# A change to a kernel

A Trainium2 kernel in Tile for eight cores. Each change is traced through the code before it is run; then its result is given, and at the end why.

## The inputs

From the reference program:

~~~python
kernel_name = 'mk_macaron_d1_jaxref_r8_2fffa6'
~~~

The reference program's inputs, by name, type and shape, before any split over the cores:

~~~text
L0_attn_hidden_states: bfloat16 [8, 256, 512]
L0_attn_Wq: bfloat16 [4096, 512]
L0_attn_Wk: bfloat16 [1024, 512]
L0_attn_Wv: bfloat16 [1024, 512]
L0_attn_Wo: bfloat16 [512, 4096]
L0_ffn_router_w: bfloat16 [512, 16]
L0_ffn_router_b: bfloat16 [16]
L0_ffn_router_bias: bfloat16 [16]
L0_ffn_ew1: bfloat16 [16, 512, 128]
L0_ffn_eb1: bfloat16 [16, 128]
L0_ffn_ew2: bfloat16 [16, 512, 128]
L0_ffn_eb2: bfloat16 [16, 128]
L0_ffn_ew3: bfloat16 [16, 128, 512]
L0_ffn_eb3: bfloat16 [16, 512]
L0_ffn_sw1: bfloat16 [512, 256]
L0_ffn_sb1: bfloat16 [256]
L0_ffn_sw2: bfloat16 [512, 256]
L0_ffn_sb2: bfloat16 [256]
L0_ffn_sw3: bfloat16 [256, 512]
L0_ffn_sb3: bfloat16 [512]
~~~

## The kernel

This version passes the check below.

~~~python
import numpy as np
import ml_dtypes
import concourse.tile as tile
import concourse.bass as bass
from concourse import mybir
from concourse.kernels.custom_comms.operand import get_peer_info
from concourse.libnrt import PhysicalAddress, logical_to_physical_core_id
BF = mybir.dt.bfloat16
F32 = mybir.dt.float32
U32 = mybir.dt.uint32
I32 = mybir.dt.int32
ACTF = mybir.ActivationFunctionType
ALU = mybir.AluOpType
AX = mybir.AxisListType
ET = mybir.EngineType
S, E, H, KV, D = 256, 512, 32, 8, 128
NE, INTER, SI = 16, 128, 256
WARM0, WARM2, WARM3 = 31, 26, 8
NS = 5
SCALE = 1.0 / float(np.sqrt(D))
NEG = -1e30
WHY = "an index that max_index found in a row of 16"
WHYN = "a count of 16 flags"
def input_shard_spec():
    return {"L0_attn_hidden_states": (("core_a", "core_b", "hbm"), None, None)}
def kernel(tc, ins, outs):
    nc = tc.nc
    out = outs[0]
    x_in = ins["L0_attn_hidden_states"]
    def I(k):
        h = ins["L0_ffn_" + k]
        return h[tuple(slice(None) for _ in h.shape)]
    Wq, Wk, Wv, Wo = (ins["L0_attn_W" + c] for c in "qkvo")
    inv = 1.0 / (10000.0 ** (np.arange(0, D, 2, dtype=np.float32) / D))
    ang = np.arange(S, dtype=np.float32)[None, :] * inv[:, None]
    ang = np.concatenate([ang, ang], 0)
    sgn = np.concatenate([np.ones((64, 1)), -np.ones((64, 1))], 0)
    tabs = np.stack([np.cos(ang), np.sin(ang) * sgn], 1).astype(ml_dtypes.bfloat16)
    tabs_d = nc.inline_tensor(tabs, name="rope_tabs")
    ii = np.arange(128)
    mA = np.where(ii[None, :] >= ii[:, None], 0.0, NEG)
    mB = np.where(ii[None, :] <= ii[:, None], 0.0, NEG)
    eye = np.eye(128)
    io = np.concatenate([np.tile(np.arange(16)[None], (128, 1)), np.arange(128)[:, None], np.full((128, 1), -0.5)], 1)
    cst = np.concatenate([eye, np.ones((128, 16)), 2 * eye, io, 0.5 * eye, 4 * eye], 1).astype(ml_dtypes.bfloat16)
    cst_d = nc.inline_tensor(cst, name="cst_tab")
    msk = np.concatenate([np.tile(mA, 4), np.tile(mB, 4)], 1).astype(ml_dtypes.bfloat16)
    msk_d = nc.inline_tensor(msk, name="msk_tab")
    with (
        tc.sbuf_pool(name="w", bufs=1) as W,
        tc.sbuf_pool(name="a", bufs=1) as A,
        tc.sbuf_pool(name="t", bufs=2) as T,
        tc.psum_pool(name="ps", bufs=4) as PS,
        tc.psum_pool(name="tp", bufs=2) as PT,
        tc.psum_pool(name="acc", bufs=2) as PA,
    ):
        zero = W.tile([128, 128], BF, name="zero")
        nc.vector.memset(zero[:], 0.0)
        tiny = W.tile([128, 1], F32, name="tiny")
        nc.scalar.activation(tiny[:], zero[:, 0:1], ACTF.Exp)
        x = [A.tile([128, E], BF, name=f"x{t}") for t in range(2)]
        for t in range(2):
            nc.sync.dma_start(x[t][:], x_in[0, t * 128:(t + 1) * 128, :])
        cs = W.tile([128, 546], BF, name="cs")
        nc.sync.dma_start(cs[:], cst_d[:])
        ident, ones, ident2, identh, ident4 = cs[:, 0:128], cs[:, 128:144], cs[:, 144:272], cs[:, 290:418], cs[:, 418:546]
        rw = W.tile([128, 4, NE], BF, name="rw")
        nc.sync.dma_start(rw[:], I("router_w").rearrange("(p c) e -> p c e", c=4))
        rbb = W.tile([128, 2, NE], BF, name="rbb")
        nc.sync.dma_start(rbb[:, 0, :], I("router_b")[None, :].broadcast_to([128, NE]))
        nc.sync.dma_start(rbb[:, 1, :], I("router_bias")[None, :].broadcast_to([128, NE]))
        iot = W.tile([128, 18], F32, name="iot")
        nc.gpsimd.tensor_copy(iot[:], cs[:, 272:290])
        iota, iotap = iot[:, 0:16], iot[0:16, 16:17]
        mhalf_t = W.tile([128, 1], F32, name="mhalf")
        nc.vector.memset(mhalf_t[:], -0.5)
        mhalf = mhalf_t[:]
        sb = W.tile([2, 2, 128], BF, name="sb")
        nc.gpsimd.dma_start(sb[:, 0, :], I("sb1").rearrange("(a b) -> a b", b=128))
        nc.gpsimd.dma_start(sb[:, 1, :], I("sb2").rearrange("(a b) -> a b", b=128))
        sw1 = W.tile([128, 4, SI], BF, name="sw1")
        sw2 = W.tile([128, 4, SI], BF, name="sw2")
        sw3 = W.tile([128, 2, E], BF, name="sw3")
        nc.sync.dma_start(sw1[:], I("sw1").rearrange("(p c) i -> p c i", c=4))
        nc.sync.dma_start(sw2[:], I("sw2").rearrange("(p c) i -> p c i", c=4))
        nc.sync.dma_start(sw3[:], I("sw3").rearrange("(k p) e -> p k e", p=128))
        eb = W.tile([16, 2, 128], BF, name="eb")
        nc.sync.dma_start(eb[:, 0, :], I("eb1"))
        nc.sync.dma_start(eb[:, 1, :], I("eb2"))
        b3 = W.tile([17, E], BF, name="b3")
        nc.sync.dma_start(b3[0:16, :], I("eb3"))
        nc.sync.dma_start(b3[16:17, :], I("sb3")[None, :])
        b3x2 = W.tile([17, E], BF, name="b3x2")
        msk_t = W.tile([128, 1024], BF, name="msk")
        mask = [msk_t[:, 0:512], msk_t[:, 512:1024]]
        tabs_t = W.tile([128, 2, S], BF, name="tabs")
        big = W.tile([128, 3, NE, E], BF, name="big")
        bigf = big[:].rearrange("p a b c -> p (a b c)")
        WvT = bigf[:, 0:4096].rearrange("p (c n) -> p c n", c=4)
        WkT = bigf[:, 4096:8192].rearrange("p (c n) -> p c n", c=4)
        WqT = [bigf[:, 8192 + 2048 * g:8192 + 2048 * (g + 1)].rearrange("p (c n) -> p c n", c=4) for g in range(KV)]
        WoT = W.tile([128, KV, 4, E], BF, name="WoT")
        nc.sync.dma_start_transpose(WvT, Wv[:, :])
        def load_attn_weights():
            nc.sync.dma_start_transpose(WkT, Wk[:, :])
            for g in range(KV + 4):
                if g < KV:
                    nc.sync.dma_start_transpose(WqT[g], Wq[g * 512:(g + 1) * 512, :])
                if g == 0:
                    nc.sync.dma_start(tabs_t[:], tabs_d[:])
                    nc.sync.dma_start(msk_t[:], msk_d[:])
                if g >= 4:
                    nc.sync.dma_start_transpose(WoT[:, g - 4], Wo[:, (g - 4) * 512:(g - 3) * 512])
        aside = []
        def psum(shape, dt, name):
            return PT.tile(shape, dt, name=name, tag="tp") if aside else PS.tile(shape, dt, name=name, tag="ps")
        def warm(n):
            wp = psum([128, 128], F32, "warm")
            for _ in range(n):
                nc.tensor.matmul(wp[:], lhsT=zero[:], rhs=zero[:], start=True, stop=True)
        warm(WARM0)
        sbT = W.tile([128, 4], F32, name="sbT")
        sbh = W.tile([128, 2], F32, name="sbh")
        def shared_bias():
            sb_ps = psum([128, 4], F32, "sb_ps")
            for j in range(2):
                nc.tensor.matmul(sb_ps[:, 2 * j:2 * j + 2], lhsT=sb[:, j, :], rhs=ident[0:2, 0:2], start=True, stop=True)
            return sb_ps
        def keep_shared_bias(sb_ps):
            nc.vector.tensor_copy(sbT[:], sb_ps[:])
            nc.vector.tensor_scalar(sbh[:], sb_ps[:, 0:2], 0.5, None, ALU.mult)
        def layernorm_steps(src, strided, dst, eps=1e-5, copy=None, on_act=False):
            st = T.tile([128, 6], F32, name="st")
            nc.vector.bn_stats(st[:], src)
            if copy is not None:
                nc.scalar.copy(copy, src)
                src = copy
            yield
            mv = T.tile([128, 2], F32, name="mv")
            nc.vector.bn_aggr(mv[:], st[:])
            ve = T.tile([128, 1], F32, name="ve")
            nc.vector.tensor_scalar(ve[:], mv[:, 1:2], eps, None, ALU.add)
            yield
            rstd = T.tile([128, 1], F32, name="rstd")
            nc.gpsimd.tensor_tensor(rstd[:], ve[:], mhalf, ALU.pow)
            yield
            xn = T.tile([128, E], BF, name="xn")
            nc.vector.tensor_scalar(xn[:], src, mv[:, 0:1], rstd[:], ALU.subtract, ALU.mult)
            yield
            tp = psum([128, 4, 128], BF, "tpx")
            for c in range(4):
                src_c = xn[:].rearrange("p (q c) -> p c q", c=4)[:, c, :] if strided else xn[:, c * 128:(c + 1) * 128]
                nc.tensor.transpose(tp[:, c, :], src_c, ident)
            yield
            (nc.scalar.copy if on_act else nc.vector.tensor_copy)(dst, tp[:])
            yield
        class FFN:
            def __init__(self, srcs, tag, resident, copies=None, steps=False):
                self.steps = self.route(srcs, tag, resident, copies or [None] * len(srcs))
                self.hs = [[] for _ in srcs]
                self.inner = False
                self.acc = [None] * len(srcs)
                if not steps:
                    for _ in self.steps:
                        pass
            def route(self, srcs, tag, resident, copies):
                self.nt, self.tag, self.resident = nt, _, _ = len(srcs), tag, resident
                self.n = n = 128 * nt
                self.xT = A.tile([128, 4, n], BF, name="xT_" + tag)
                self.gT = A.tile([17, n], BF, name="gT_" + tag)
                gate = A.tile([128, nt, 17], BF, name="gate_" + tag)
                nc.gpsimd.memset(gate[:, :, 16:17], 1.0)
                early = tag != "f20"
                if early:
                    rT = W.tile([128, 4, n], BF, name="rT" + str(nt), tag="slx")
                    rstd = T.tile([128, nt], F32, name="rstd_r" + str(nt), bufs=1)
                    xcs = []
                    yield from self.centre(srcs, xcs, rstd, rT)
                else:
                    rT = self.xT
                    for mark in layernorm_steps(srcs[0], True, self.xT[:], copy=copies[0]):
                        yield mark
                lg = psum([128, nt, NE], F32, "lg")
                for t in range(nt):
                    for c in range(4):
                        nc.tensor.matmul(lg[:, t, :], lhsT=rT[:, c, t * 128:(t + 1) * 128], rhs=rw[:, c, :],
                                         start=(c == 0), stop=(c == 3))
                yield "logits"
                l = T.tile([128, nt, NE], F32, name="l" + str(nt), bufs=1)
                if early:
                    for t in range(nt):
                        nc.vector.scalar_tensor_tensor(l[:, t, :], lg[:, t, :], rstd[:, t:t + 1], rbb[:, 0, :], ALU.mult, ALU.add)
                else:
                    nc.vector.tensor_tensor(l[:], lg[:], rbb[:, 0:1, :].broadcast_to([128, nt, NE]), ALU.add)
                nm = T.tile([128, nt], F32, name="nm" + str(nt))
                nc.vector.tensor_reduce(nm[:], l[:], axis=AX.X, op=ALU.max, negate=True)
                yield "maxed"
                ex = T.tile([128, nt, NE], F32, name="ex" + str(nt), bufs=1)
                sm = T.tile([128, nt], F32, name="sm" + str(nt))
                for t in range(nt):
                    nc.scalar.activation(ex[:, t, :], l[:, t, :], ACTF.Exp, bias=nm[:, t:t + 1], accum_out=sm[:, t:t + 1])
                yield
                tps = []
                if early:
                    for t in range(nt):
                        xn = T.tile([128, E], BF, name="xn")
                        nc.vector.tensor_scalar(xn[:], xcs[t][:], rstd[:, t:t + 1], None, ALU.mult)
                        tp = self.turn(xn)
                        tps.append(tp)
                    yield "normal"
                rs = T.tile([128, nt], F32, name="rs" + str(nt))
                nc.vector.reciprocal(rs[:], sm[:])
                sc = T.tile([128, nt, NE], F32, name="sc" + str(nt), bufs=1)
                m8 = T.tile([128, nt, 8], F32, name="m8" + str(nt), bufs=1)
                i8 = T.tile([128, nt, 8], U32, name="i8" + str(nt), bufs=1)
                for t in range(nt):
                    nc.vector.scalar_tensor_tensor(sc[:, t, :], ex[:, t, :], rs[:, t:t + 1], rbb[:, 1, :], ALU.mult, ALU.add)
                for t in range(nt):
                    nc.vector.max(m8[:, t, :], sc[:, t, :])
                for t in range(nt):
                    nc.vector.max_index(i8[:, t, :], m8[:, t, :], sc[:, t, :])
                for t, tp in enumerate(tps):
                    (nc.scalar.copy if nt == 2 else nc.vector.tensor_copy)(self.xT[:, :, t * 128:(t + 1) * 128], tp[:])
                oh = T.tile([128, nt, 2, NE], BF, name="oh" + str(nt), bufs=1)
                nc.vector.tensor_tensor(oh[:], iota[:, None, None, :].broadcast_to([128, nt, 2, NE]),
                                        i8[:, :, 0:2, None].broadcast_to([128, nt, 2, NE]), ALU.is_equal)
                nz = T.tile([128, nt, NE], BF, name="nz" + str(nt), bufs=1)
                nc.vector.tensor_tensor(nz[:], oh[:, :, 0, :], oh[:, :, 1, :], ALU.add)
                yield
                cn = psum([16, NE], F32, "cn")
                for t in range(nt):
                    nc.tensor.matmul(cn[:], lhsT=ones, rhs=nz[:, t, :], start=(t == 0), stop=(t == nt - 1))
                gab = T.tile([128, nt, 2, NE], F32, name="gab" + str(nt), bufs=1)
                nc.vector.tensor_tensor(gab[:], oh[:], m8[:, :, 0:2, None].broadcast_to([128, nt, 2, NE]), ALU.mult)
                nc.vector.tensor_tensor(gate[:, :, 0:16], gab[:, :, 0, :], gab[:, :, 1, :], ALU.add)
                def gate_rows():
                    gps = psum([17, n], BF, "gps")
                    for t in range(nt):
                        nc.tensor.transpose(gps[:, t * 128:(t + 1) * 128], gate[:, t, :], ident)
                    return gps
                if tag == "f21":
                    gps = gate_rows()
                yield "counted"
                self.key = key = A.tile([16, NE], F32, name="key_" + tag)
                nc.vector.scalar_tensor_tensor(key[:], cn[:], 32.0, iota[0:16, :], ALU.mult, ALU.add)
                self.ixlo = A.tile([16, 8], U32, name="ixlo_" + tag)
                self.idx = A.tile([16, 16], U32, name="idx_" + tag)
                self.k8 = k8 = A.tile([16, 8], F32, name="k8_" + tag)
                nc.vector.max(k8[:], key[:])
                self.regs = {}
                self.nf = T.tile([16, NE], F32, name="nf")
                nact = T.tile([16, 1], F32, name="nact")
                nc.vector.tensor_scalar(self.nf[:], key[:], 31.5, 0.0, ALU.is_gt, ALU.add, accum_out=nact[:])
                nc.vector.max_index(self.ixlo[:], k8[:], key[:])
                self.ni = A.tile([16, 1], I32, name="ni_" + tag)
                nc.vector.tensor_copy(self.ni[:], nact[:])
                self.P = A.tile([16, 16], BF, name="P_" + tag)
                nc.vector.tensor_scalar(self.P[:, 0:8], self.ixlo[:], iotap, None, ALU.is_equal)
                yield "ranked"
                if tag != "f21":
                    gps = gate_rows()
                self.G = A.tile([128, NE, n], BF, name="G_" + tag, tag={"f1": "qT", "f20": "G", "f21": "kT"}[tag])
                yield
                bps = self.bias_rows(0)
                nc.vector.tensor_copy(self.gT[:], gps[:])
                yield
                self.bT = A.tile([128, 2, 16], F32, name="bT_" + tag)
                self.bh = A.tile([128, 16], F32, name="bh_" + tag)
                self.keep_biases(0, bps)
                self.w = {}
            def turn(self, xn):
                tp = psum([128, 4, 128], BF, "tpx")
                for c in range(4):
                    nc.tensor.transpose(tp[:, c, :], xn[:].rearrange("p (q c) -> p c q", c=4)[:, c, :], ident)
                return tp
            def centre(self, srcs, xcs, rstd, rT):
                st, mv, ve = ([T.tile([128, k], F32, name=nm) for _ in srcs] for nm, k in (("st", 6), ("mv", 2), ("ve", 1)))
                xcs += [T.tile([128, E], BF, name="xc", tag="raw", bufs=5) for _ in srcs]
                nc.vector.bn_stats(st[0][:], srcs[0])
                yield "stats"
                nc.vector.bn_aggr(mv[0][:], st[0][:])
                nc.vector.tensor_scalar(xcs[0][:], srcs[0], mv[0][:, 0:1], None, ALU.subtract)
                nc.vector.tensor_scalar(ve[0][:], mv[0][:, 1:2], 1e-5, None, ALU.add)
                nc.gpsimd.tensor_tensor(rstd[:, 0:1], ve[0][:], mhalf, ALU.pow)
                yield "mean"
                tps = [self.turn(xcs[0])]
                if len(srcs) == 2:
                    sm = T.tile([128, 1], F32, name="xsum")
                    nc.scalar.activation(xcs[1][:], srcs[1], ACTF.Copy, accum_out=sm[:])
                    nmean = T.tile([128, 1], F32, name="nmean")
                    nc.scalar.activation(nmean[:], sm[:], ACTF.Copy, scale=-1.0 / E)
                    nc.scalar.activation(xcs[1][:], srcs[1], ACTF.Identity, bias=nmean[:])
                    tps.append(self.turn(xcs[1]))
                    nc.vector.bn_stats(st[1][:], srcs[1])
                yield "centred"
                nc.vector.tensor_copy(rT[:, :, 0:128], tps[0][:])
                if len(srcs) == 2:
                    nc.vector.bn_aggr(mv[1][:], st[1][:])
                    nc.vector.tensor_scalar(ve[1][:], mv[1][:, 1:2], 1e-5, None, ALU.add)
                    nc.gpsimd.tensor_tensor(rstd[:, 1:2], ve[1][:], mhalf, ALU.pow)
                    nc.vector.tensor_copy(rT[:, :, 128:256], tps[1][:])
                yield "evacuated"
            def bias_rows(self, s0):
                bps = psum([128, 2, 8], F32, "bps")
                for j in range(2):
                    nc.tensor.matmul(bps[:, j, :], lhsT=eb[:, j, :], rhs=self.P[:, s0:s0 + 8], start=True, stop=True)
                return bps
            def keep_biases(self, s0, bps):
                nc.vector.tensor_copy(self.bT[:, :, s0:s0 + 8], bps[:])
                nc.vector.tensor_scalar(self.bh[:, s0:s0 + 8], bps[:, 0, :], 0.5, None, ALU.mult)
            def rank_rest(self):
                key2 = T.tile([16, NE], F32, name="key2")
                nc.vector.match_replace(key2[:], self.k8[:], self.key[:], -1.0)
                k8b = T.tile([16, 8], F32, name="k8b")
                nc.vector.max(k8b[:], key2[:])
                nc.vector.max_index(self.idx[:, 8:16], k8b[:], key2[:])
                nc.vector.tensor_copy(self.idx[:, 0:8], self.ixlo[:])
                nc.vector.tensor_scalar(self.P[:, 8:16], self.idx[:, 8:16], iotap, None, ALU.is_equal)
                self.keep_biases(8, self.bias_rows(8))
            def load_regs(self, s0, n):
                _, vals = nc.values_load_multi_w_load_instructions(
                    (self.ixlo if s0 + n <= 8 else self.idx)[0:1, s0:s0 + n], engines=[ET.PE] if self.resident else [ET.SP], min_val=0,
                    max_val=NE - 1, skip_runtime_bounds_check_because=WHY)
                for j, v in enumerate(vals):
                    self.regs[s0 + j] = v
                    if self.resident:
                        self.w[s0 + j] = [big[:, k, bass.ds(v, 1), :].rearrange("p o i -> p (o i)") for k in range(3)]
            def load(self, s, e=None):
                e = self.regs[s] if e is None else e
                w = W.tile([128, 3, E], BF, name=f"slot{s}_{self.tag}", tag=f"sl{s}")
                for j, nm in enumerate(("ew1", "ew2")):
                    nc.sync.dma_start(w[:, j, :].rearrange("p (c i) -> p c i", c=4),
                                  I(nm)[bass.ds(e, 1)].rearrange("o (p c) i -> p (o c) i", c=4))
                self.last_load = nc.sync.dma_start(w[:, 2, :], I("ew3")[bass.ds(e, 1)].rearrange("o p e -> p (o e)"))
                self.w[s] = [w[:, k, :] for k in range(3)]
            def gates(self, s0, ns):
                n = self.n
                per = 512 // n
                for s in range(s0, s0 + ns, per):
                    per = min(per, s0 + ns - s)
                    gp = psum([128, per, n], F32, "gp")
                    for j in range(per):
                        nc.tensor.matmul(gp[:, j, :], lhsT=self.P[:, s + j:s + j + 1].broadcast_to([16, 128]),
                                         rhs=self.gT[0:16, :], start=True, stop=True)
                    nc.scalar.copy(self.G[:, s:s + per, :], gp[:])
            def hidden(self, ts, w1, w2, bh, b1, b2, w3, g, spread=None):
                lo, n = ts[0] * 128, 128 * len(ts)
                hp = psum([128, 2, n], F32, "hp")
                h2 = psum([128, n], F32, "hp2")[:] if spread == "dve" else hp[:, 1, :]
                for w, h in ((w1, hp[:, 0, :]), (w2, h2)):
                    for c in range(4):
                        nc.tensor.matmul(h, lhsT=w(c), rhs=self.xT[:, c, lo:lo + n], start=(c == 0), stop=(c == 3))
                if not self.resident:
                    s1 = T.tile([128, n], BF, name="s1", bufs=2)
                    nc.scalar.activation(s1[:], hp[:, 0, :], ACTF.Silu, bias=b1)
                    return ts, hp, s1, None, b2, w3, g
                za = T.tile([128, n], F32, name="za", bufs=3)
                nc.scalar.activation(za[:], hp[:, 0, :], ACTF.Identity, bias=b1)
                if spread == "dve":
                    u = T.tile([128, n], F32, name="zz", bufs=2)
                    nc.vector.scalar_tensor_tensor(u[:], h2, b2, g, ALU.add, ALU.mult)
                elif g is not None:
                    gz = T.tile([128, n], F32, name="gz", bufs=3)
                    nc.gpsimd.tensor_tensor(gz[:], za[:], g, ALU.mult)
                    za = gz
                th = T.tile([128, n], F32, name="th", tag="s1" if self.inner else "th", bufs=2 if self.inner else 3)
                nc.scalar.activation(th[:], hp[:, 0, :], ACTF.Tanh, bias=bh, scale=0.5)
                if spread == "dve":
                    return ts, za, u, th, b2, w3, None
                if spread == "pool":
                    hb = T.tile([128, n], F32, name="hb", bufs=2)
                    nc.scalar.activation(hb[:], hp[:, 1, :], ACTF.Identity, bias=b2)
                    u = T.tile([128, n], F32, name="zz", bufs=2)
                    nc.gpsimd.tensor_tensor(u[:], za[:], hb[:], ALU.mult)
                    return ts, None, u, th, b2, w3, None
                return ts, hp, za, th, b2, w3, None
            def hidden_fin(self, unit, last=None):
                ts, hp, ag, th, b2, w3, g = unit[:7]
                n = 128 * len(ts)
                if th is not None and hp is None:
                    u = ag
                elif last is not None and len(unit) == 8:
                    u = unit[7]
                elif th is not None:
                    u = T.tile([128, n], F32, name="zz", tag="hg" if self.inner else "zz", bufs=5 if self.inner else 2)
                    nc.vector.scalar_tensor_tensor(u[:], hp[:, 1, :], b2, ag[:], ALU.add, ALU.mult)
                if last is not None and len(unit) == 7:
                    lu = T.tile([128, n], F32, name="hb", bufs=2)
                    nc.vector.tensor_tensor(lu[:], last[2][:], last[1][:], ALU.mult)
                hh = T.tile([128, n], BF, name="hh", tag="hh" if g is not None or self.inner else "hhs", bufs=4)
                if th is not None:
                    nc.vector.scalar_tensor_tensor(hh[:], th[:], 1.0, u[:], ALU.add, ALU.mult)
                else:
                    nc.vector.scalar_tensor_tensor(hh[:], hp[:, 1, :], b2, ag[:], ALU.add, ALU.mult)
                if g is not None:
                    hg = T.tile([128, n], BF, name="hg", bufs=5)
                    nc.vector.tensor_tensor(hg[:], hh[:], g, ALU.mult)
                    hh = hg
                for j, t in enumerate(ts):
                    self.hs[t].append((hh[:, j * 128:(j + 1) * 128], w3))
                return lu if last is not None and len(unit) == 7 else None
            def down(self, t, stop=False):
                for k, (hh, w3) in enumerate(self.hs[t]):
                    nc.tensor.matmul(self.acc[t][:], lhsT=hh, rhs=w3, start=False,
                                     stop=stop and k == len(self.hs[t]) - 1)
                self.hs[t] = []
            def residual(self, t, eye, src):
                self.acc[t] = PA.tile([128, E], F32, name="facc", tag="acc")
                nc.tensor.matmul(self.acc[t][:], lhsT=eye, rhs=src[:], start=True, stop=False)
            def shared(self, ts, k, spread=None):
                return self.hidden(ts, lambda c: sw1[:, c, k * 128:(k + 1) * 128], lambda c: sw2[:, c, k * 128:(k + 1) * 128],
                                   sbh[:, k:k + 1], sbT[:, k:k + 1], sbT[:, 2 + k:3 + k], sw3[:, k, :], None, spread)
            def slot(self, ts, s, spread=None):
                w = self.w[s]
                return self.hidden(ts, lambda c: w[0][:, c * 128:(c + 1) * 128], lambda c: w[1][:, c * 128:(c + 1) * 128],
                                   self.bh[:, s:s + 1], self.bT[:, 0, s:s + 1], self.bT[:, 1, s:s + 1], w[2],
                                   self.G[:, s, ts[0] * 128:(ts[-1] + 1) * 128], spread)
            def any_slot(self, i):
                Ps = T.tile([16, 1], BF, name="Ps")
                nc.vector.tensor_copy(Ps[:], self.P[:, bass.ds(i, 1)])
                bs = T.tile([128, 3], F32, name="bs")
                for j in range(2):
                    nc.vector.tensor_copy(bs[:, j:j + 1], self.bT[:, j, bass.ds(i, 1)])
                nc.vector.tensor_copy(bs[:, 2:3], self.bh[:, bass.ds(i, 1)])
                ix = T.tile([1, 1], U32, name="ix")
                nc.vector.tensor_copy(ix[:], self.idx[0:1, bass.ds(i, 1)])
                e = nc.values_load(ix[0:1, 0:1], engines=[ET.PE] if self.resident else [ET.SP], min_val=0,
                                   max_val=NE - 1, skip_runtime_bounds_check_because=WHY)
                if self.resident:
                    w = [big[:, k, bass.ds(e, 1), :].rearrange("p o i -> p (o i)") for k in range(3)]
                else:
                    self.load("x", e)
                    w = self.w["x"]
                n = self.n
                gp = psum([128, n], F32, "gp")
                nc.tensor.matmul(gp[:], lhsT=Ps[:].broadcast_to([16, 128]), rhs=self.gT[0:16, :], start=True, stop=True)
                g = T.tile([128, n], BF, name="g1")
                nc.scalar.copy(g[:], gp[:])
                ts = list(range(self.nt))
                self.hidden_fin(self.hidden(
                    ts, lambda c: w[0][:, c * 128:(c + 1) * 128], lambda c: w[1][:, c * 128:(c + 1) * 128],
                    bs[:, 2:3], bs[:, 0:1], bs[:, 1:2], w[2], g[:]))
                for t in ts:
                    self.down(t)
            def bias3(self, t, stop=False):
                nc.tensor.matmul(self.acc[t][:], lhsT=self.gT[:, t * 128:(t + 1) * 128], rhs=(b3x2 if self.resident else b3)[:],
                                 start=False, stop=stop)
        x2 = [A.tile([128, E], BF, name=f"x2_{t}") for t in range(2)]
        def active(ni):
            return nc.values_load(ni[0:1, 0:1], min_val=0, max_val=NE, skip_runtime_bounds_check_because=WHYN)
        def rest(fs, n_act):
            aside.append(1)
            with tc.If(n_act > NS):
                for f in fs:
                    held, f.hs, f.inner = f.hs, [[] for _ in f.hs], True
                    if f.resident:
                        f.load_regs(NS, 2)
                    f.gates(NS, 2)
                    for s in range(NS, NS + 2):
                        f.hidden_fin(f.slot(list(range(f.nt)), s))
                        for t in range(f.nt):
                            f.down(t)
                    f.hs, f.inner = held, False
                with tc.If(n_act > NS + 2):
                    for f in fs:
                        f.rank_rest()
                    with tc.For_i(NS + 2, n_act, 1) as i:
                        for f in fs:
                            held, f.hs, f.inner = f.hs, [[] for _ in f.hs], True
                            f.any_slot(i)
                            f.hs, f.inner = held, False
            aside.clear()
        f1 = FFN([x[0][:], x[1][:]], "f1", False, steps=True)
        def f1_route():
            for k, mark in enumerate(f1.steps):
                if mark == "logits":
                    sb_ps = shared_bias()
                    warm(12)
                if mark == "normal":
                    keep_shared_bias(sb_ps)
                    for t in range(2):
                        f1.residual(t, ident2, x[t])
                if mark == "counted":
                    sh0 = f1.shared([0, 1], 0)
                if mark == "ranked":
                    f1.hidden_fin(sh0)
            sh1 = f1.shared([0, 1], 1)
            for t in range(2):
                f1.down(t)
            f1.gates(0, NS)
            f1.hidden_fin(sh1)
            warm(4)
            for t in range(2):
                f1.down(t)
        with tc.manual_schedule(engines={ET.PE, ET.DVE, ET.Activation}):
            f1_route()
        f1.load_regs(0, NS + 2)
        for s in range(NS + 2):
            f1.load(s)
        with tc.issue_after(f1.last_load.ins):
            load_attn_weights()
        rest([f1], active(f1.ni))
        xaT = A.tile([128, 4, S], BF, name="xaT")
        v = A.tile([128, 2, KV * D], BF, name="v")
        def v_proj(t, n):
            pv = psum([128, 512], F32, "pv")
            for c in range(4):
                nc.tensor.matmul(pv[:], lhsT=xaT[:, c, t * 128:(t + 1) * 128], rhs=WvT[:, c, n * 512:(n + 1) * 512],
                                 start=(c == 0), stop=(c == 3))
            nc.scalar.copy(v[:, t, n * 512:(n + 1) * 512], pv[:])
            yield
        def proj_rope(w, dst, scale, t=None, add_eng=nc.gpsimd):
            n = S if t is None else 128
            sl = slice(0, S) if t is None else slice(t * 128, (t + 1) * 128)
            cosb, sinb = (tabs_t[:, k:k + 1, sl].broadcast_to([128, 2, n]) for k in range(2))
            pq = psum([128, 2, n], F32, "pq")
            for j in range(2):
                for c in range(4):
                    nc.tensor.matmul(pq[:, j, :], lhsT=w[:, c, j * 128:(j + 1) * 128], rhs=xaT[:, c, sl],
                                     start=(c == 0), stop=(c == 3))
            raw = T.tile([128, 2, n], BF, name="raw", bufs=5)
            nc.scalar.activation(raw[:], pq[:], ACTF.Copy, scale=scale)
            yield
            qc = T.tile([128, 2, n], BF, name="qc", bufs=3)
            nc.vector.tensor_tensor(qc[:], raw[:], cosb, ALU.mult)
            qs = T.tile([128, 2, n], BF, name="qs", bufs=3)
            nc.vector.tensor_tensor(qs[0:64], raw[64:128], sinb[64:128], ALU.mult)
            nc.vector.tensor_tensor(qs[64:128], raw[0:64], sinb[0:64], ALU.mult)
            add_eng.tensor_tensor(dst[:, :, sl], qc[:], qs[:], ALU.add)
        kT = A.tile([128, KV, S], BF, name="kT")
        qT = A.tile([128, H, S], BF, name="qT")
        oacc = {}
        x3 = [A.tile([128, E], BF, name=f"x3_{t}") for t in range(2)]
        def all_of(*gens):
            for gen in gens:
                for _ in gen:
                    pass
        def k_proj(j, **kw):
            return proj_rope(WkT[:, :, j * 256:(j + 1) * 256], kT[:, 2 * j:2 * j + 2, :], 1.0, **kw)
        def q_proj(g, j, **kw):
            return proj_rope(WqT[g][:, :, j * 256:(j + 1) * 256], qT[:, g * 4 + 2 * j:g * 4 + 2 * j + 2, :], SCALE, **kw)
        with tc.manual_schedule(engines={ET.PE, ET.DVE}):
            f1.bias3(1)
            units = []
            for s in range(NS):
                units.append(f1.slot([0, 1], s))
                if s > 0:
                    for t in range(2):
                        f1.down(t)
                    f1.hidden_fin(units[s - 1])
            for t in range(2):
                f1.down(t)
            f1.hidden_fin(units[-1])
            f1.bias3(0)
            for t in range(2):
                f1.down(t, stop=True)
            ln0, ln1 = (layernorm_steps(f1.acc[t][:], False, xaT[:, :, t * 128:(t + 1) * 128], 4e-5, x2[t][:], True)
                        for t in range(2))
            next(ln0)
            next(ln0)
            next(ln0)
            next(ln1)
            next(ln0)
            next(ln1)
            next(ln1)
            warm(WARM2)
            next(ln0)
            next(ln0)
            first = [k_proj(0, t=0, add_eng=nc.vector), q_proj(0, 0, t=0, add_eng=nc.vector)]
            next(first[0])
            next(ln1)
            next(ln1)
            next(first[1])
            next(ln1)
            all_of(*first, v_proj(0, 0), k_proj(0, t=1, add_eng=nc.vector), q_proj(0, 0, t=1, add_eng=nc.vector))
        seq = [(g, 0) for g in range(KV)] + [(g, 1) for g in range(KV)]
        N = len(seq)
        sps, nms, prs, pns, pts, ats = {}, {}, {}, {}, {}, {}
        v_at = {0: (1, 0), 1: (1, 1), 5: (0, 1)}
        def scores(i):
            g, b = seq[i]
            qs_, ks_ = b * 128, (1 - b) * 128
            sps[i] = sp = psum([128, 4, 128], F32, "sp")
            nc.tensor.matmul(sp[:].rearrange("p h q -> p (h q)"), lhsT=ident, rhs=mask[b], start=True, stop=True)
            for h in range(4):
                nc.tensor.matmul(sp[:, h, :], lhsT=qT[:, g * 4 + h, qs_:qs_ + 128], rhs=kT[:, g, ks_:ks_ + 128],
                                 start=False, stop=True, skip_group_check=True)
        def rowmax(i):
            nms[i] = nmx = T.tile([128, 4], F32, name="nmx", bufs=4)
            nc.vector.tensor_reduce(nmx[:], sps[i][:], axis=AX.X, op=ALU.max, negate=True)
        def expo(i):
            sp = sps.pop(i)
            nmx = nms.pop(i)
            p = T.tile([128, 4, 128], BF, name="p", bufs=3)
            sums = T.tile([128, 4], F32, name="sums", bufs=4)
            for h in range(4):
                nc.scalar.activation(p[:, h, :], sp[:, h, :], ACTF.Exp, bias=nmx[:, h:h + 1],
                                     accum_out=sums[:, h:h + 1])
            prs[i] = p, sums
        def norm(i):
            p, sums = prs.pop(i)
            rec = T.tile([128, 4], F32, name="rec", bufs=4)
            nc.vector.reciprocal(rec[:], sums[:])
            pns[i] = pn = T.tile([128, 4, 128], BF, name="pn", bufs=3)
            for h in (2, 3, 0, 1):
                (nc.gpsimd if KV <= i < N - 2 and h >= 2 else nc.vector).tensor_scalar(pn[:, h, :], p[:, h, :], rec[:, h:h + 1], None, ALU.mult)
        def transp(i):
            pn = pns.pop(i)
            pT_ps = PT.tile([128, 4, 128], BF, name="pT_ps", tag="tp")
            for h in (0, 1, 2, 3):
                nc.tensor.transpose(pT_ps[:, h, :], pn[:, h, :], ident)
            pts[i] = pT = T.tile([128, 512], BF, name="pT", bufs=3)
            nc.scalar.copy(pT[:], pT_ps[:].rearrange("p h q -> p (h q)"))
        def av(i):
            g, b = seq[i]
            ps = PT.tile([128, 4, 128], F32, name="av", tag="tp")
            nc.tensor.matmul(ps[:].rearrange("p h q -> p (h q)"), lhsT=v[:, 1 - b, g * 128:(g + 1) * 128], rhs=pts.pop(i)[:],
                             start=True, stop=True)
            ats[i] = aT = T.tile([128, 4, 128], BF, name="aT", bufs=4)
            if i < 3:
                nc.scalar.copy(aT[:], ps[:])
            else:
                nc.vector.tensor_copy(aT[:], ps[:])
        def wo(i):
            g, b = seq[i]
            aT = ats.pop(i)
            if g == 0:
                oacc[b] = PA.tile([128, E], F32, name="oacc", tag="acc")
                nc.tensor.matmul(oacc[b][:], lhsT=identh, rhs=x2[b][:], start=True, stop=False)
            for h in range(4):
                nc.tensor.matmul(oacc[b][:], lhsT=aT[:, h, :], rhs=WoT[:, g, h, :],
                                 start=False, stop=(g == KV - 1 and h == 3))
        def experts(k):
            nm = ("ew1", "ew2", "ew3")[k]
            for e0 in range(0, NE, 4):
                if k < 2:
                    nc.sync.dma_start(big[:, k, e0:e0 + 4, :].rearrange("p e (c i) -> p e c i", c=4),
                                      I(nm)[e0:e0 + 4].rearrange("e (p c) i -> p e c i", c=4))
                else:
                    nc.sync.dma_start(big[:, k, e0:e0 + 4, :], I(nm)[e0:e0 + 4].rearrange("e p n -> p e n"))
        all_of(q_proj(0, 1), k_proj(1), q_proj(1, 0), q_proj(1, 1), k_proj(2), q_proj(2, 0))
        old = [q_proj(2, 1), k_proj(3)]
        for gen in old:
            next(gen)
        f2 = []
        units = []
        route_at = {(KV + 4, 1), (KV + 5, 0), (KV + 5, 1), (KV + 6, 0), (KV + 6, 2), (KV + 7, 0), (KV + 7, 2),
                    (KV + 8, 0), (KV + 8, 1), (KV + 8, 2), (KV + 9, 2), (KV + 10, 0), (KV + 10, 1)}
        def route_step(i, j):
            if (i, j) == (KV + 4, 1):
                f2.append(FFN([oacc[0][:]], "f20", True, [x3[0][:]], steps=True))
            if (i, j) in route_at:
                next(f2[0].steps, None)
        def unit(k):
            units.append(f2[0].shared([0], k) if k < 2 else f2[0].slot([0], k - 2, "pool"))
        def fin(k):
            f2[0].hidden_fin(units[k])
        def ffn_jobs(i):
            f20 = f2[0]
            if i == N + 2:
                wo(N - 2)
                all_of(f20.steps)
                f20.load_regs(0, NS)
                f20.gates(0, NS)
                wo(N - 1)
                unit(0)
        with tc.manual_schedule(engines={ET.PE, ET.Activation, ET.DVE, ET.Pool}):
            for i in range(N + 3):
                gens = []
                if i in v_at:
                    gens.append(v_proj(*v_at[i]))
                if i + 3 < KV:
                    gens += [q_proj(i + 3, 0), q_proj(i + 3, 1, **({"add_eng": nc.vector} if i + 4 == KV else {}))]
                if i < N:
                    scores(i)
                    rowmax(i)
                    expo(i)
                if 0 <= i - 1 < N:
                    norm(i - 1)
                all_of(*old)
                for gen in gens[:1]:
                    next(gen)
                route_step(i, 0)
                if 0 <= i - 5 < N:
                    wo(i - 5)
                if 0 <= i - 2 < N:
                    transp(i - 2)
                route_step(i, 1)
                for gen in gens[1:]:
                    next(gen)
                old = gens
                if 0 <= i - 3 < N:
                    av(i - 3)
                route_step(i, 2)
                if i == KV:
                    nc.vector.tensor_scalar(b3x2[:], b3[:], 2.0, None, ALU.mult)
                if i > N:
                    ffn_jobs(i)
                if i in (2, 5, 7):
                    experts({2: 1, 5: 0, 7: 2}[i])
            f20, f21 = f2[0], FFN([oacc[1][:]], "f21", True, steps=True)
            f2.append(f21)
            def chain():
                next(f21.steps, None)
            chain()
            f20.residual(0, ident4, x3[0])
            unit(1)
            chain()
            fin(0)
            unit(2)
            chain()
            chain()
            fin(1)
            unit(3)
            chain()
            f20.down(0)
            chain()
            chain()
            nc.scalar.copy(x3[1][:], oacc[1][:])
            unit(4)
            fin(2)
            chain()
            f20.down(0)
            chain()
            fin(3)
            unit(5)
            v0 = f21.shared([0], 0, "pool")
            chain()
            fin(4)
            f20.down(0)
            f21.residual(0, ident4, x3[1])
            warm(WARM3)
            chain()
            nimax = A.tile([16, 1], I32, name="nimax")
            nc.vector.tensor_tensor(nimax[:], f20.ni[:], f21.ni[:], ALU.max)
            n_act = active(nimax)
            chain()
            chain()
            chain()
            fin(5)
            f21.hidden_fin(v0)
            f21.load_regs(0, NS)
        mine = [A.tile([128, E], BF, name=f"mine{t}") for t in range(2)]
        every = [WoT[:, 2 * t:2 * t + 2].rearrange("p g h e -> p (g h) e") for t in range(2)]
        rest(f2, n_act)
        with tc.collective(replica_groups=[list(range(8))], shared_outs=every, sems=4) as cc:
            def routes(arm):
                rank = arm.logical % 8
                pas = [PhysicalAddress.from_phys(logical_to_physical_core_id(arm.logical - rank + r, arm.node_id_4),
                                                 node_id=arm.node_id_4) for r in range(8)]
                return rank, [get_peer_info(pa, pas[0]) for pa in pas]
            def send(t):
                for arm in tc.SwitchCoreId([ET.Pool]):
                    rank, peers = routes(arm)
                    if rank:
                        to = peers[rank]
                        cc.remote_dma(every[t][:, rank], mine[t][:], remote_sem=cc.sems[2 * t + rank // 4], pid=to.peer_pid,
                                      routing_id=to.peer_routing_id, dma_engine_mask=to.peer_dma_mask)
                    elif t == 0:
                        cc.wait_entry_barrier(synchronizes=[every[0]])
            def store():
                for arm in tc.SwitchCoreId([ET.Pool, ET.SP]):
                    rank, peers = routes(arm)
                    if rank == 0:
                        for t in range(2):
                            nc.sync.dma_start(out[0, t * 128:(t + 1) * 128, :], mine[t][:])
                            for k, (a, b) in enumerate(((1, 4), (4, 8))):
                                cc.wait_inc(cc.sems[2 * t + k], sum(bin(p.peer_dma_mask).count("1") for p in peers[a:b]),
                                            acquire=[every[t][:, a:b]])
                                nc.sync.dma_start(out[a:b, t * 128:(t + 1) * 128, :].rearrange("r p e -> p r e"),
                                                  every[t][:, a:b])
            with tc.manual_schedule(engines={ET.PE, ET.Activation, ET.DVE}):
                units2 = [f21.shared([0], 1)]
                f21.gates(0, NS)
                unit(6)
                f21.bias3(0)
                f20.down(0)
                f21.down(0)
                units2.append(f21.slot([0], 0))
                fin(6)
                units2.append(f21.slot([0], 1))
                f21.hidden_fin(units2[0])
                f20.down(0)
                f20.bias3(0, True)
                f21.hidden_fin(units2[1])
                nc.scalar.activation(mine[0][:], f20.acc[0][:], ACTF.Copy, scale=0.25)
                units2.append(f21.slot([0], 2))
                f21.down(0)
                send(0)
                for s in range(3, NS):
                    f21.hidden_fin(units2[s - 1])
                    units2.append(f21.slot([0], s, "dve" if s == NS - 1 else None))
                    f21.down(0)
                lu = f21.hidden_fin(units2[-2], units2[-1])
                f21.down(0)
                f21.hidden_fin((*units2[-1], lu), ())
                f21.down(0, stop=True)
                nc.scalar.activation(mine[1][:], f21.acc[0][:], ACTF.Copy, scale=0.25)
            send(1)
            store()
~~~

## The check

Each version is built for the chip and then run in the instruction-level simulator with its race detector on. The run must end, and the outputs must be finite and agree with the reference within bounds. A version can fail by a data race, a semaphore race, a deadlock, NaN or inf, wrong values, a read of memory that it has not written, or a refusal by the build. The simulator fills memory that was never written with NaN and refuses most reads of bytes that still belong to an earlier tile. Tile gives a tile its slot at its first write; tiles of one tag take their slots in the order in which the code first writes them, while other ready work may be reordered; a deadlock over slots is found when the kernel is built.

## Change 1, to the kernel above

~~~diff
--- before.py
+++ after.py
@@ -374,19 +374,20 @@
                     nc.gpsimd.tensor_tensor(u[:], za[:], hb[:], ALU.mult)
                     return ts, None, u, th, b2, w3, None
                 return ts, hp, za, th, b2, w3, None
-            def hidden_fin(self, unit, last=None):
-                ts, hp, ag, th, b2, w3, g = unit[:7]
+            def product(self, unit):
+                lu = T.tile([128, 128], F32, name="hb", bufs=2)
+                nc.vector.tensor_tensor(lu[:], unit[2][:], unit[1][:], ALU.mult)
+                return lu
+            def hidden_fin(self, unit, u=None):
+                ts, hp, ag, th, b2, w3, g = unit
                 n = 128 * len(ts)
-                if th is not None and hp is None:
+                if u is not None:
+                    pass
+                elif th is not None and hp is None:
                     u = ag
-                elif last is not None and len(unit) == 8:
-                    u = unit[7]
                 elif th is not None:
                     u = T.tile([128, n], F32, name="zz", tag="hg" if self.inner else "zz", bufs=5 if self.inner else 2)
                     nc.vector.scalar_tensor_tensor(u[:], hp[:, 1, :], b2, ag[:], ALU.add, ALU.mult)
-                if last is not None and len(unit) == 7:
-                    lu = T.tile([128, n], F32, name="hb", bufs=2)
-                    nc.vector.tensor_tensor(lu[:], last[2][:], last[1][:], ALU.mult)
                 hh = T.tile([128, n], BF, name="hh", tag="hh" if g is not None or self.inner else "hhs", bufs=4)
                 if th is not None:
                     nc.vector.scalar_tensor_tensor(hh[:], th[:], 1.0, u[:], ALU.add, ALU.mult)
@@ -398,15 +399,13 @@
                     hh = hg
                 for j, t in enumerate(ts):
                     self.hs[t].append((hh[:, j * 128:(j + 1) * 128], w3))
-                return lu if last is not None and len(unit) == 7 else None
-            def down(self, t, stop=False):
-                for k, (hh, w3) in enumerate(self.hs[t]):
-                    nc.tensor.matmul(self.acc[t][:], lhsT=hh, rhs=w3, start=False,
-                                     stop=stop and k == len(self.hs[t]) - 1)
+            def down(self, t):
+                for hh, w3 in self.hs[t]:
+                    nc.tensor.matmul(self.acc[t][:], lhsT=hh, rhs=w3, start=False, stop=True, skip_group_check=True)
                 self.hs[t] = []
             def residual(self, t, eye, src):
                 self.acc[t] = PA.tile([128, E], F32, name="facc", tag="acc")
-                nc.tensor.matmul(self.acc[t][:], lhsT=eye, rhs=src[:], start=True, stop=False)
+                nc.tensor.matmul(self.acc[t][:], lhsT=eye, rhs=src[:], start=True, stop=True)
             def shared(self, ts, k, spread=None):
                 return self.hidden(ts, lambda c: sw1[:, c, k * 128:(k + 1) * 128], lambda c: sw2[:, c, k * 128:(k + 1) * 128],
                                    sbh[:, k:k + 1], sbT[:, k:k + 1], sbT[:, 2 + k:3 + k], sw3[:, k, :], None, spread)
@@ -442,9 +441,9 @@
                     bs[:, 2:3], bs[:, 0:1], bs[:, 1:2], w[2], g[:]))
                 for t in ts:
                     self.down(t)
-            def bias3(self, t, stop=False):
+            def bias3(self, t):
                 nc.tensor.matmul(self.acc[t][:], lhsT=self.gT[:, t * 128:(t + 1) * 128], rhs=(b3x2 if self.resident else b3)[:],
-                                 start=False, stop=stop)
+                                 start=False, stop=True, skip_group_check=True)
         x2 = [A.tile([128, E], BF, name=f"x2_{t}") for t in range(2)]
         def active(ni):
             return nc.values_load(ni[0:1, 0:1], min_val=0, max_val=NE, skip_runtime_bounds_check_because=WHYN)
@@ -553,7 +552,7 @@
             f1.hidden_fin(units[-1])
             f1.bias3(0)
             for t in range(2):
-                f1.down(t, stop=True)
+                f1.down(t)
             ln0, ln1 = (layernorm_steps(f1.acc[t][:], False, xaT[:, :, t * 128:(t + 1) * 128], 4e-5, x2[t][:], True)
                         for t in range(2))
             next(ln0)
@@ -740,35 +739,40 @@
             fin(5)
             f21.hidden_fin(v0)
             f21.load_regs(0, NS)
-        mine = [A.tile([128, E], BF, name=f"mine{t}") for t in range(2)]
+        parts = [(0, 0, E), (1, 0, E // 2), (1, E // 2, E)]
+        mine = [A.tile([128, e1 - e0], BF, name=f"mine{k}") for k, (t, e0, e1) in enumerate(parts)]
         every = [WoT[:, 2 * t:2 * t + 2].rearrange("p g h e -> p (g h) e") for t in range(2)]
         rest(f2, n_act)
-        with tc.collective(replica_groups=[list(range(8))], shared_outs=every, sems=4) as cc:
+        with tc.collective(replica_groups=[list(range(8))], shared_outs=every, sems=6) as cc:
             def routes(arm):
                 rank = arm.logical % 8
                 pas = [PhysicalAddress.from_phys(logical_to_physical_core_id(arm.logical - rank + r, arm.node_id_4),
                                                  node_id=arm.node_id_4) for r in range(8)]
                 return rank, [get_peer_info(pa, pas[0]) for pa in pas]
-            def send(t):
+            def send(k):
+                t, e0, e1 = parts[k]
                 for arm in tc.SwitchCoreId([ET.Pool]):
                     rank, peers = routes(arm)
                     if rank:
                         to = peers[rank]
-                        cc.remote_dma(every[t][:, rank], mine[t][:], remote_sem=cc.sems[2 * t + rank // 4], pid=to.peer_pid,
+                        cc.remote_dma(every[t][:, rank, e0:e1], mine[k][:], remote_sem=cc.sems[2 * k + rank // 4], pid=to.peer_pid,
                                       routing_id=to.peer_routing_id, dma_engine_mask=to.peer_dma_mask)
-                    elif t == 0:
+                    elif k == 0:
                         cc.wait_entry_barrier(synchronizes=[every[0]])
             def store():
                 for arm in tc.SwitchCoreId([ET.Pool, ET.SP]):
                     rank, peers = routes(arm)
                     if rank == 0:
-                        for t in range(2):
-                            nc.sync.dma_start(out[0, t * 128:(t + 1) * 128, :], mine[t][:])
-                            for k, (a, b) in enumerate(((1, 4), (4, 8))):
-                                cc.wait_inc(cc.sems[2 * t + k], sum(bin(p.peer_dma_mask).count("1") for p in peers[a:b]),
-                                            acquire=[every[t][:, a:b]])
-                                nc.sync.dma_start(out[a:b, t * 128:(t + 1) * 128, :].rearrange("r p e -> p r e"),
-                                                  every[t][:, a:b])
+                        for k in range(3):
+                            t, e0, e1 = parts[k]
+                            nc.sync.dma_start(out[0, t * 128:(t + 1) * 128, e0:e1], mine[k][:])
+                        for k, near in ((0, 1), (0, 0), (1, 1), (2, 1), (1, 0), (2, 0)):
+                            t, e0, e1 = parts[k]
+                            a, b = (1, 4) if near else (4, 8)
+                            cc.wait_inc(cc.sems[2 * k + 1 - near], sum(bin(p.peer_dma_mask).count("1") for p in peers[a:b]),
+                                        acquire=[every[t][:, a:b, e0:e1]])
+                            nc.sync.dma_start(out[a:b, t * 128:(t + 1) * 128, e0:e1].rearrange("r p e -> p r e"),
+                                              every[t][:, a:b, e0:e1])
             with tc.manual_schedule(engines={ET.PE, ET.Activation, ET.DVE}):
                 units2 = [f21.shared([0], 1)]
                 f21.gates(0, NS)
@@ -781,7 +785,7 @@
                 units2.append(f21.slot([0], 1))
                 f21.hidden_fin(units2[0])
                 f20.down(0)
-                f20.bias3(0, True)
+                f20.bias3(0)
                 f21.hidden_fin(units2[1])
                 nc.scalar.activation(mine[0][:], f20.acc[0][:], ACTF.Copy, scale=0.25)
                 units2.append(f21.slot([0], 2))
@@ -789,12 +793,21 @@
                 send(0)
                 for s in range(3, NS):
                     f21.hidden_fin(units2[s - 1])
-                    units2.append(f21.slot([0], s, "dve" if s == NS - 1 else None))
+                    if s == NS - 1:
+                        us = [f21.product(units2[-1])]
+                    units2.append(f21.slot([0], s, "dve" if s >= NS - 2 else None))
                     f21.down(0)
-                lu = f21.hidden_fin(units2[-2], units2[-1])
+                us.append(f21.product(units2[-1]))
+                f21.hidden_fin(units2[-2], us[0])
                 f21.down(0)
-                f21.hidden_fin((*units2[-1], lu), ())
-                f21.down(0, stop=True)
-                nc.scalar.activation(mine[1][:], f21.acc[0][:], ACTF.Copy, scale=0.25)
+                f21.hidden_fin(units2[-1], us[1])
+                (hh, w3), = f21.hs[0]
+                for k in range(2):
+                    nc.tensor.matmul(f21.acc[0][:, k * 256:(k + 1) * 256], lhsT=hh, rhs=w3[:, k * 256:(k + 1) * 256], start=False,
+                                     stop=True, skip_group_check=True)
+                    nc.scalar.activation(mine[1 + k][:], f21.acc[0][:, k * 256:(k + 1) * 256], ACTF.Copy, scale=0.25)
+            send(1)
+            send(2)
+            store()
             send(1)
             store()
~~~

### Trace

1. The hunks in order.
 - `product` is new. It takes a [128,128] F32 tile of tag "hb" (bufs=2). `hidden_fin` takes `u` directly in place of `last`.
 - `down`, `residual` and `bias3` now carry `stop=True`, with `skip_group_check=True` on the accumulating matmuls. These touch tag "acc" in PSUM.
 - The caller of `f1.down` loses its `stop`.
 - `parts` has three entries. `mine` becomes three tiles of widths 512, 256 and 256, and `sems` goes from 4 to 6.
 - `send(k)` and `store()` are indexed by part: semaphores `2 * k + rank // 4`, columns `e0:e1` of `every[t]`.
 - `f20.bias3(0, True)` loses its flag.
 - The tail uses "dve" for slots 3 and 4, two products, a last down-projection in two halves with two copies, and then `send(1)`, `send(2)`, `store()`. The context lines `send(1)` and `store()` stand after them.

2. PSUM flags. `residual` writes all 512 columns with `start=True`, and every later matmul into that accumulator has `start=False`. Does `stop=True` in the middle end the accumulation? The Trainium skill's PSUM page states that `last_mm` has no observable effect and the bits stay set until the next `first_mm`. The sums are unchanged, and a `down` with an empty list issues nothing. Closed.

3. The tail of `units2`. Before the loop it holds shared 1, slot 0, slot 1 and slot 2 at indices 0 to 3.
 - At s=3, `hidden_fin(units2[2])` finishes slot 1, and slot 3 is appended with "dve" at index 4.
 - At s=4, `hidden_fin(units2[3])` finishes slot 2. `product(units2[-1])` then takes slot 3, whose tuple is `ts, za, u, th, b2, w3, None`, so `unit[2]` and `unit[1]` are `u` and `za`. Slot 4 is appended at index 5.
 - After the loop, `product` takes slot 4. `hidden_fin(units2[-2], us[0])` finishes slot 3 and `hidden_fin(units2[-1], us[1])` finishes slot 4.
 The pairing is right. With `g` None and `th` present, `hh = (th + 1) * u`, where u = (h2+b2)·g·za: the same product as before.

4. Could the slots of "zz" (bufs=2) lock up? Its first writes are slot 1's fin, slot 3's u, slot 2's fin, slot 4's u. Slot 4's u finds a place free: slot 3's u was last read by the product issued before it on the same engine. For "th" and "za" (bufs=3), slots 2, 3 and 4 are alive at most together, and slot 1 was finished at s=3 before slot 3 was made. For "hb", two products are alive and the older users are the "pool" units, read through "zz" long before. Closed.

5. The split down-projection. `(hh, w3), = f21.hs[0]` needs exactly one entry: `f21.down(0)` emptied the list and the last `hidden_fin` appended one. The two matmuls cover columns 0:256 and 256:512, each accumulating. The ScalarE copy of the first half reads the bank that the second matmul writes. A collision there would be an error by the PSUM page, but Tile serializes any two engines in one bank of a tensor. Closed.

6. `mine`: 1024 + 512 + 512 bytes per partition, against 2 × 1024 before. No growth. The sends' shapes are [128, 512] and [128, 256], matching `every[t][:, rank, e0:e1]`. Indices 0 to 5 fit `sems=6`.

7. The first set of sends and one `store()`, taken alone. Let m be the mask count of a peer. Ranks 1 to 3 increment semaphore 2k and ranks 4 to 7 increment 2k+1. `store()` waits with `2 * k + 1 - near`, so near=1 gives 2k for peers 1:4 and near=0 gives 2k+1 for peers 4:8. The six pairs each occur once, and the sums match one send per peer. With one send of each part, the waits balance.

8. What runs after that? The new lines `send(1)`, `send(2)`, `store()` are additions, and the old `send(1)` and `store()` are unremoved context. The hunk header agrees: 21 lines after, counted with both sets. So the executed order is `send(0)`, `send(1)`, `send(2)`, `store()`, `send(1)`, `store()`.

9. Counts per semaphore on rank 0, in sends and waits:
 - Semaphores 0 and 1 (part 0): one send per peer, two waits.
 - Semaphores 2 and 3 (part 1): two sends per peer, two waits.
 - Semaphores 4 and 5 (part 2): one send per peer, two waits.
 The body of `wait_inc` is not printed. By its name and its count argument, each call awaits that many further increments. On that reading the second `store()` stops at `cc.sems[0]`, because no peer sends part 0 again: a hang on rank 0.

10. Is something met before that hang? On ranks 1 to 7 the `store()` arm does nothing, since `if rank == 0` is false. Nothing there waits for rank 0 before the second `send(1)`. Rank 1 therefore issues two DMAs, both incrementing `sems[2]`, with nothing from rank 0 between them.

11. Rank 0's third wait in the first `store()` is on `sems[2]`, for the sum over peers 1 to 3. That sum can be reached by two sends of rank 1 and one of rank 2 while rank 3 has landed nothing. So different increments can meet this wait, and the second set of increments is not ordered with it. `sems[3]` has the same defect. This comes before the second `store()` in program order, so it precedes the hang.

12. Data on the same path: the second `send(1)` rewrites `every[1][:, rank, 0:256]` on rank 0 while the first `store()` may be reading it out through `nc.sync.dma_start`. No acknowledgement orders the two. The values are identical, but the accesses are unordered. Whether the sender's second DMA waits for its first is not shown; the DMA page says two DMAs on one queue are not ordered by it.

13. Weighing. The arithmetic of the tail is sound. The leftover second `send(1)` and `store()` break the protocol. The semaphore fault at `sems[2]` and `sems[3]` holds on every schedule, because nothing orders the repeated increments with rank 0's first wait, and that wait comes ahead of the starved wait on `sems[0]`. The hang ranks next, and the unordered rewrite of `every[1]` third. The forecast is a semaphore race.

Verdict before the run: it fails with a semaphore race (chance of passing: 2 in 100).

### Result

The version failed with a data race.

~~~text
concourse.bass_interp.WorkerRaceCondition: Worker process crashed during simulation: 1 (exit code 1)
Worker 1 raised bass_rust.RaceCondition: Multi-core race on WoT_150: prior op issued by core 2, current op issued by core 2 (detected on core 0)
WRITE(WoT_150) without proper synchronization with prior op WRITE(WoT_150) that updates collective_2_88 to 16, but this WRITE only waited on collective_2_88 >= 0.
Prior Instruction I-2947 :  PL RemoteDMAHostgenTriggerAnt wait:S[monotonic_255]>=R[Pool_monotonic_255_cnt] out=[dt.bfloat16@WoT_150_set+5120:[[16384, 128], [1, 256]]] in=[dt.bfloat16@mine1_2055_set:[[256, 128], [1, 256]]] local_sem_update=SyncUpdate(sync_type='semaphore', id=134, ant_name='DMAHOSTGEN2_88', update_mode='sem-add-imm', update_value=16, update_reg=None) dma_engine_masks=[65535] alu_ops=[0] n_srcs=[1] n_dsts=[1] dst_core_ids=[4] dst_routing_ids=[0] dst_write_sems=[103] dst_write_sem_names=['collective_2_88'] src_core_ids=[256] src_read_sems=[256] src_read_sem_names=['']  layer=time [cut]
Current Instruction I-4806 :  PL RemoteDMAHostgenTriggerAnt wait:S[monotonic_255]>=R[Pool_monotonic_255_cnt] out=[dt.bfloat16@WoT_150_set+5120:[[16384, 128], [1, 256]]] in=[dt.bfloat16@mine1_2055_set:[[256, 128], [1, 256]]] local_sem_update=SyncUpdate(sync_type='semaphore', id=132, ant_name='DMAHOSTGEN0_88', update_mode='sem-add-imm', update_value=16, update_reg=None) dma_engine_masks=[65535] alu_ops=[0] n_srcs=[1] n_dsts=[1] dst_core_ids=[4] dst_routing_ids=[0] dst_write_sems=[103] dst_write_sem_names=['collective_2_88'] src_core_ids=[256] src_read_sems=[256] src_read_sem_names=['']  layer=ti [cut]
Prior Instruction Traceback:
File "kernel.py", line 809, in kernel
send(1)
File "kernel.py", line 758, in send
cc.remote_dma(every[t][:, rank, e0:e1], mine[k][:], remote_sem=cc.sems[2 * k + rank // 4], pid=to.peer_pid,
~~~

## Trying a fix

Step 12 of the trace found this fault: nothing orders the second `send(1)`. Instructions I-2947 and I-4806, both issued by core 2, write `WoT_150` at offset 5120, 256 columns, and both raise `collective_2_88`; the current write waited only on >= 0. The prior traceback names `send(1)`, line 809. The repair must leave one send per part.

~~~diff
--- before.py
+++ after.py
@@ -810,4 +810,2 @@
             send(2)
             store()
-            send(1)
-            store()
~~~

Each peer now writes each part of `every` once and raises each of its semaphores once, and the one `store()` announces each of the six counts once, so sends and waits balance. The new risk is a fault the race hid: the `acquire` ranges of parts 1 and 2 share one tile, the half copies share one bank, and the slots of "zz", "hb" and "th" are reused in the tail. The trace's steps 3, 4 and 7 support these, so a pass is likely. Chance of passing: 88 in 100.

The patched version passed the check.

The patched version passed, which confirms that the leftover calls carried the fault; it was not run on a chip. The patch cures it, adds no order and keeps all three parts. Two sentences of the try need correcting. One is "Step 12 of the trace found this fault": step 12 paired the rewrite with rank 0's read and left the order of the sender's two DMAs open. The other is "The trace's steps 3, 4 and 7 support these": the bank that the half copies share is treated in step 5. Removing only `send(1)`, or only the second `store()`, was not tested.

## Why change 1 failed

The Trainium skill's DMA page gives the rule: a DMA's write is not ordered after an earlier DMA's write, even on the same engine and queue. The earlier DMA's completion semaphore, once it has its full count, shows that its data has landed. The kernel before change 1 called `send(1)` once, so each slice of `every[1]` had one remote write and needed no such wait.

The overlapping write alone stores identical bytes, since `mine[1]` is written once. The duplicate does more. If every peer's mask is 65535, as printed for core 2, each send adds 16. The count of 48 for `sems[2]` can then be met by rank 1 twice and rank 2 once, with rank 3's rows stale. The second `store()` also brings the announced total on `sems[0]` to 96, while that semaphore gains only 48, so rank 0 would wait for ever (not run).

On a chip this version would therefore be harmed, although the reported pair of writes alone would not corrupt a byte.

The trace in hindsight. Step 13 went wrong in its ranking: "The forecast is a semaphore race." The unordered increments that it names are real, but it put them first and the rewrite of `every[1]` third, and the run reported two writes to one slice. Step 10 had already noted two DMAs from one rank "with nothing from rank 0 between them". Both target the same slice, so the write after write was readable before the run, with no reader involved.

Steps 9, 11 and 13 treat `wait_inc` as a place where rank 0 stops. It executes nothing there; on rank 0 of this kernel only later accesses to the `acquire` buffers, and the kernel's end, wait. The starved count is real, but it holds the second `store()`'s reads of `every[0]` and the kernel's end, not the call itself. The patched version has neither the doubled counts nor the starved one.

To carry over. When a change adds sends and leaves old ones standing, compare the destination slice of each remote write with that of every earlier one, from the same core or another. Where two sends write one slice, the second must be ordered after the first has landed, for instance by a wait on the first's completion, apart from how the receiver's counts add up.
